# A change to a kernel

A Trainium2 kernel in Tile for eight cores. Each change is traced through the code before it is run; then its result is given, and at the end why.

## The inputs

From the reference program:

~~~python
kernel_name = 'mk_adaln_d1_jaxref_r4_e1a56e'
~~~

The reference program's inputs, by name, type and shape, before any split over the cores:

~~~text
L0_attn_x: bfloat16 [4, 2048, 256]
L0_attn_w_qkv: bfloat16 [256, 768]
L0_attn_w_proj: bfloat16 [256, 256]
L0_attn_b_proj: bfloat16 [256]
L0_ffn_gate_w: bfloat16 [8, 256]
L0_ffn_w_gate: bfloat16 [8, 256, 352]
L0_ffn_w_up: bfloat16 [8, 256, 352]
L0_ffn_w_down: bfloat16 [8, 352, 256]
L0_ffn_sw_gate: bfloat16 [256, 704]
L0_ffn_sw_up: bfloat16 [256, 704]
L0_ffn_sw_down: bfloat16 [704, 256]
L0_c: bfloat16 [4, 256]
L0_wmod: bfloat16 [256, 1536]
~~~

## The kernel

This version passes the check below.

~~~python
import numpy as np
import concourse.bass as bass
import concourse.tile as tile
from concourse import mybir
BF = mybir.dt.bfloat16
F32 = mybir.dt.float32
I32 = mybir.dt.int32
A = mybir.ActivationFunctionType
OP = mybir.AluOpType
AX = mybir.AxisListType
S, D, H, HD = 2048, 256, 16, 16
E, F, FS = 8, 352, 704
NF = 28
EF = E * F
EPS = 1e-5
SAFE = 60.0
def input_shard_spec():
    b = ("core_a", "core_b")
    return {"L0_attn_x": (b, None, None), "L0_c": (b, None)}
def _tables():
    import ml_dtypes
    bf = ml_dtypes.bfloat16
    inv = 1.0 / 10000.0 ** (np.arange(0, HD, 2, dtype=np.float32) / HD)
    p = np.arange(128)
    ropek = np.zeros((2, 128, 16, 3, 8), np.float32)
    ropeq = np.zeros((2, 128, 8, 3, 8), np.float32)
    mask = np.zeros((2, 128, 64), np.float32)
    nmask = np.zeros((2, 128, 2, 4, 128), np.float32)
    for c in range(2):
        for b in range(16):
            own = p < 64
            pos = 128 * b + 2 * (p % 64) + np.where(own, c, 1 - c)
            a = pos[:, None].astype(np.float32) * inv[None]
            ropek[c, :, b, 0], ropek[c, :, b, 1], ropek[c, :, b, 2] = np.cos(a), np.sin(a), -np.sin(a)
        for i in range(8):
            a = (256 * i + 2 * p + c)[:, None].astype(np.float32) * inv[None]
            ropeq[c, :, i, 0], ropeq[c, :, i, 1], ropeq[c, :, i, 2] = np.cos(a), np.sin(a), -np.sin(a)
        kpos = 2 * (p % 64) + np.where(p < 64, c, 1 - c)
        qpos = 2 * np.arange(64) + c
        mask[c] = np.where(kpos[:, None] <= qpos[None, :], 3e38, 0.0)
        for t in range(2):
            for b in range(4):
                qp = 256 * t + 2 * p + c
                nmask[c, :, t, b] = np.where(128 * b + kpos[None, :] <= qp[:, None], 0.0, -1e30)
    ropeq *= 0.25
    ident = np.eye(128, dtype=np.float32)
    tri = np.zeros((128, 8, 8), np.float32)
    for e in range(8):
        tri[:, e, :e] = 1.0
    return dict(
        ropek=ropek.reshape(2, 128, -1).astype(bf),
        ropeq=ropeq.reshape(2, 128, -1).astype(bf),
        mask=mask.astype(bf),
        nmask=nmask.reshape(2, 128, -1).astype(bf),
        identb=ident.astype(bf),
        identf=ident,
        tri=tri.reshape(128, 64),
    )
def kernel(tc, ins, outs):
    nc = tc.nc
    out = outs[0]
    T = {k: nc.inline_tensor(v, name=f"tbl_{k}") for k, v in _tables().items()}
    x, cvec, wmod_d = ins["L0_attn_x"], ins["L0_c"], ins["L0_wmod"]
    par = nc.sync.partition_id() % 2
    cdram = nc.dram_tensor("cdram", [5, 8, 256], BF)
    from contextlib import ExitStack
    with ExitStack() as st:
        con = st.enter_context(tc.sbuf_pool(name="con", bufs=1))
        wk = st.enter_context(tc.sbuf_pool(name="wk", bufs=2))
        ppool = st.enter_context(tc.sbuf_pool(name="pp", bufs=4))
        ps = st.enter_context(tc.psum_pool(name="ps", bufs=1))
        ET = mybir.EngineType
        GROUPS = [(0, 1), (2, 3), (4, 5), (6,), (7,)]
        pending = []
        def drain(keep=0):
            while len(pending) > keep:
                pending.pop(0)()
        def work(shape, dt=F32, name="work"):
            drain(2)
            return ps.tile(shape, dt, name=name, tag="work", bufs=3)
        identb = con.tile([128, 128], BF, name="identb")
        identf = con.tile([128, 128], F32, name="identf")
        xo = con.tile([128, 8, D], BF, name="xo")
        xt = con.tile([128, 8, D], BF, name="xt")
        xv = x[:, :, :].rearrange("o (i p two) d -> two p (o i) d", p=128, two=2)
        other = 1 - par
        def load_x(G):
            nc.sync.dma_start(out=xo[:, 2 * G:2 * G + 2, :], in_=xv[bass.ds(par, 1), :, 2 * G:2 * G + 2, :].squeeze(0))
            nc.sync.dma_start(out=xt[:, 2 * G:2 * G + 2, :], in_=xv[bass.ds(other, 1), :, 2 * G:2 * G + 2, :].squeeze(0))
        cT = con.tile([128, 2], BF, name="cT")
        wmod = con.tile([128, 2, 6 * D], BF, name="wmod", tag="wm")
        wmv = wmod_d[:, :].rearrange("(k p) n -> p k n", p=128)
        wqkv = con.tile([128, 2, 768], BF, name="wqkv")
        ropek = con.tile([128, 16, 3, 8], BF, name="ropek")
        ropeq = con.tile([128, 8, 3, 8], BF, name="ropeq")
        mask = con.tile([128, 64], BF, name="mask")
        nmask = con.tile([128, 2, 512], BF, name="nmask")
        kmax = con.tile([128, 1], F32, name="kmax")
        wproj = con.tile([128, 2, D], BF, name="wproj")
        bproj = con.tile([128, D], BF, name="bproj")
        gatew = con.tile([8, D], BF, name="gatew")
        tri = con.tile([128, 8, 8], F32, name="tri")
        wg = con.tile([128, 2, NF * 128], BF, name="wg")
        wu = con.tile([128, 2, NF * 128], BF, name="wu")
        wd = con.tile([128, NF, D], BF, name="wd")
        mhalf = con.tile([128, 4], F32, name="mhalf")
        th = con.tile([128, 2], F32, name="th")
        sc = con.tile([128, 2], BF, name="sc")
        modv = con.tile([128, 8], F32, name="modv")
        def load_early():
            load_x(0)
            with nc.allow_non_contiguous_dma(reason="256 elements"):
                nc.scalar.dma_start(out=cT[:], in_=cvec[0, :].rearrange("(k p) -> p k", p=128))
            nc.scalar.dma_start(out=wmod[:, :, 0:512], in_=wmv[:, :, 0:512])
            nc.scalar.dma_start(out=identb[:], in_=T["identb"][:, :])
            nc.scalar.dma_start(out=identf[:], in_=T["identf"][:, :])
            nc.sync.dma_start(out=wqkv[:], in_=ins["L0_attn_w_qkv"][:, :].rearrange("(k p) n -> p k n", p=128))
            nc.sync.dma_start(out=ropek[:].rearrange("p a b c -> p (a b c)"), in_=T["ropek"][bass.ds(par, 1), :, :].squeeze(0))
            nc.sync.dma_start(out=ropeq[:].rearrange("p a b c -> p (a b c)"), in_=T["ropeq"][bass.ds(par, 1), :, :].squeeze(0))
            nc.sync.dma_start(out=mask[:], in_=T["mask"][bass.ds(par, 1), :, :].squeeze(0))
            load_x(1)
            nc.sync.dma_start(out=wmod[:, :, 512:], in_=wmv[:, :, 512:])
            for G in range(2, 4):
                load_x(G)
            nc.sync.dma_start(out=nmask[:].rearrange("p a b -> p (a b)"), in_=T["nmask"][bass.ds(par, 1), :, :].squeeze(0))
            nc.sync.dma_start(out=wproj[:], in_=ins["L0_attn_w_proj"][:, :].rearrange("(k p) n -> p k n", p=128))
            nc.sync.dma_start(out=bproj[:], in_=ins["L0_attn_b_proj"][:].unsqueeze(0).to_broadcast([128, D]))
            nc.sync.dma_start(out=gatew[:], in_=ins["L0_ffn_gate_w"][:, :])
            nc.sync.dma_start(out=tri[:].rearrange("p a b -> p (a b)"), in_=T["tri"][:, :])
            for w, en, sn in ((wg, "L0_ffn_w_gate", "L0_ffn_sw_gate"), (wu, "L0_ffn_w_up", "L0_ffn_sw_up")):
                nc.sync.dma_start(out=w[:, :, EF:EF + FS], in_=ins[sn][:, :].rearrange("(k p) f -> p k f", p=128))
                for k in range(2):
                    nc.sync.dma_start(
                        out=w[:, k, 0:EF].rearrange("p (e f) -> p e f", e=E),
                        in_=ins[en][:, k * 128:(k + 1) * 128, :].rearrange("e p f -> p e f"),
                    )
            nc.sync.dma_start(
                out=wd[:, 0:22, :], in_=ins["L0_ffn_w_down"][:, :, :].rearrange("e f d -> (e f) d").rearrange("(t p) d -> p t d", p=128)
            )
            nc.sync.dma_start(out=wd[:, 22:27, :], in_=ins["L0_ffn_sw_down"][0:640, :].rearrange("(t p) d -> p t d", p=128))
            nc.sync.dma_start(out=wd[0:64, 27, :], in_=ins["L0_ffn_sw_down"][640:704, :])
        def mod_cols(dst, blocks):
            pm = work([128, 512], name="pm")
            for n, blk in enumerate(blocks):
                for k in range(2):
                    nc.tensor.matmul(pm[:, n:n + 1], lhsT=wmod[:, k, blk * 128:(blk + 1) * 128], rhs=sc[:, k:k + 1],
                                     start=(n == 0 and k == 0), stop=(k == 1), skip_group_check=True)
            nc.vector.tensor_copy(modv[:, dst:dst + 2], pm[:, 0:2])
            nc.vector.tensor_scalar_add(modv[:, dst + 2:dst + 4], pm[:, 2:4], 1.0)
        def mod_first():
            nc.scalar.activation(th[:], cT[:], A.Tanh, scale=0.5)
            nc.vector.tensor_scalar(out=th[:], in0=th[:], scalar1=0.5, scalar2=0.5, op0=OP.mult, op1=OP.add)
            nc.vector.tensor_tensor(out=sc[:], in0=th[:], in1=cT[:], op=OP.mult)
            mod_cols(0, (0, 1, 2, 3))
        qpad = [con.tile([128, 2, H, 32], BF, name=f"qpad{G}") for G in range(2)]
        kpad = [con.tile([128, 4, H, 32], BF, name=f"kpad{G}") for G in range(2)]
        KT = con.tile([128, 4, S], BF, name="KT")
        QT = con.tile([128, 4, 1024], BF, name="QT")
        V = [con.tile([128, 4, H, 32], BF, name=f"V{G}") for G in range(4)]
        def vpad(G):
            nc.gpsimd.memset(V[G][:, :, :, 16:32], 0.0)
            nc.gpsimd.memset(V[G][:, :, :, 16:17], 1.0)
        preps, posts, bulk = [], [], []
        def pads(G):
            nc.gpsimd.memset(kpad[G][:, :, :, 16:32], 0.0)
            nc.gpsimd.memset(kpad[G][:, :, :, 16:17], 1.0)
            nc.gpsimd.memset(qpad[G][:, :, :, 16:32], 0.0)
        gab = con.tile([128, 2, D], F32, name="gab")
        bg = con.tile([128, D], F32, name="bg")
        gT = con.tile([128, 2, 8], F32, name="gT")
        def setup2():
            mod_cols(4, (6, 7, 8, 9))
            yield 250
            pg = work([128, 2, D], name="pg")
            for k in range(2):
                for n, blk in enumerate((2, 5)):
                    nc.tensor.matmul(pg[:, n, :], lhsT=sc[:, k:k + 1].to_broadcast([128, 128]), rhs=wmod[:, k, blk * D:(blk + 1) * D],
                                     start=(n == 0 and k == 0), stop=(k == 1), skip_group_check=True)
            sgn = wk.tile([128, 2, D], F32, name="sgn", tag="f2k", bufs=3)
            mag = wk.tile([128, 2, D], F32, name="mag", tag="f2k", bufs=3)
            nc.vector.tensor_scalar(out=sgn[:], in0=pg[:], scalar1=0.0, scalar2=2.0, op0=OP.is_ge, op1=OP.mult)
            nc.vector.tensor_scalar_mul(mag[:], pg[:], -1.0)
            nc.vector.tensor_tensor(out=mag[:], in0=mag[:], in1=pg[:], op=OP.max)
            yield 500
            nc.vector.tensor_scalar_max(mag[:], mag[:], 0.25)
            nc.vector.scalar_tensor_tensor(out=gab[:], in0=sgn[:], scalar=-1.0, in1=mag[:], op0=OP.add, op1=OP.mult)
            nc.vector.tensor_scalar_mul(gab[:, 1, :], gab[:, 1, :], 0.5)
            yield 260
            for k in range(2):
                nc.gpsimd.tensor_tensor(out=wproj[:, k, :], in0=wproj[:, k, :], in1=gab[:, 0, :], op=OP.mult)
            yield 260
            nc.gpsimd.tensor_tensor(out=bg[:], in0=bproj[:], in1=gab[:, 0, :], op=OP.mult)
            yield 260
            for G in (2, 3):
                vpad(G)
                yield 260
            pgt = work([128, 2, 8], BF, name="pgt")
            for k in range(2):
                nc.tensor.transpose(pgt[:, k, :], gatew[:, k * 128:(k + 1) * 128], identb[0:8, 0:8])
            nc.vector.tensor_copy(gT[:], pgt[:])
            yield 100
        def ln_stats(tiles, tag):
            n = len(tiles)
            mv = wk.tile([128, n, 2], F32, name=f"mv_{tag}")
            for j, t in enumerate(tiles):
                s6 = wk.tile([128, 6], F32, name=f"s6_{tag}", bufs=4)
                nc.vector.bn_stats(s6[:], t)
                nc.vector.bn_aggr(mv[:, j, :], s6[:])
            rs = wk.tile([128, n], F32, name=f"rs_{tag}")
            nc.vector.tensor_scalar_add(rs[:], mv[:, :, 1], EPS)
            nc.gpsimd.tensor_tensor(out=rs[:], in0=rs[:], in1=mhalf[:, 0:n], op=OP.pow)
            return mv, rs
        def prep(G):
            act = G < 2
            srcs = [xo[:, 2 * G, :], xo[:, 2 * G + 1, :], xt[:, 2 * G, :], xt[:, 2 * G + 1, :]]
            if G == 0:
                mod_first()
            mv, rs = ln_stats(srcs, "a")
            xn = wk.tile([128, 4, D], BF, name="xn", tag="xn")
            yield 0
            for j in range(4):
                nc.vector.tensor_scalar(out=xn[:, j, :], in0=srcs[j], scalar1=mv[:, j, 0:1], scalar2=rs[:, j:j + 1], op0=OP.subtract, op1=OP.mult)
            yield 0
            hT = wk.tile([128, 2, 4, 128], BF, name="hT", bufs=1)
            for k in range(2):
                pt = work([128, 4, 128], BF, name="pt")
                for j in range(4):
                    nc.tensor.transpose(pt[:, j, :], xn[:, j, k * 128:(k + 1) * 128], identb[:])
                for par_ in range(2):
                    o_ = hT[:, k, :, par_ * 64:(par_ + 1) * 64]
                    i_ = pt[:, 2 * par_:2 * par_ + 2, :].rearrange("p i (a r) -> p (i a) r", a=2)
                    if par_ and act:
                        nc.scalar.activation(o_, i_, A.Identity, scale=modv[:, 2 + k:3 + k], bias=modv[:, k:k + 1])
                    else:
                        nc.vector.tensor_scalar(out=o_, in0=i_, scalar1=modv[:, 2 + k:3 + k], scalar2=modv[:, k:k + 1], op0=OP.mult, op1=OP.add)
                yield 300
            hTo = wk.tile([128, 2, 256], BF, name="hTo", bufs=1)
            nc.vector.tensor_copy(hTo[:].rearrange("p k (b r) -> p k b r", r=64), hT[:, :, :, 0:64])
            sqk = wk.tile([128, 4, H, 16], BF, name="sqk", tag="xn")
            sqq = wk.tile([128, 2, H, 16], BF, name="sqq", bufs=1)
            def rope(dst, ps_, tab, sq):
                if act:
                    raw = wk.tile([128, 256], BF, name="raw", bufs=3)
                    nc.scalar.copy(raw[:], ps_)
                    nc.scalar.activation(sq, ps_.rearrange("p (h d) -> p h d", h=H), A.Square)
                    ps_ = raw[:]
                src = ps_.rearrange("p (h t d) -> p h t d", h=H, t=2)
                t1 = wk.tile([128, H, 2, 8], BF, name="t1")
                t2 = wk.tile([128, H, 2, 8], BF, name="t2")
                nc.vector.tensor_tensor(out=t1[:].rearrange("p h t d -> p (h t) d"), in0=src.rearrange("p h t d -> p (h t) d"),
                                        in1=tab[:, 0:1, :].to_broadcast([128, 2 * H, 8]), op=OP.mult)
                nc.vector.tensor_tensor(out=t2[:, :, 0, :], in0=src[:, :, 1, :], in1=tab[:, 2:3, :].to_broadcast([128, H, 8]), op=OP.mult)
                nc.vector.tensor_tensor(out=t2[:, :, 1, :], in0=src[:, :, 0, :], in1=tab[:, 1:2, :].to_broadcast([128, H, 8]), op=OP.mult)
                nc.gpsimd.tensor_tensor(out=dst, in0=t1[:].rearrange("p h t d -> p h (t d)"), in1=t2[:].rearrange("p h t d -> p h (t d)"), op=OP.add)
            for b in range(4):
                pk = work([128, 512], name="pk")
                for k in range(2):
                    nc.tensor.matmul(pk[:], lhsT=hT[:, k, b, :], rhs=wqkv[:, k, 256:768], start=(k == 0), stop=(k == 1))
                rope(kpad[G % 2][:, b, :, 0:16], pk[:, 0:256], ropek[:, 4 * G + b, :, :], sqk[:, b])
                if act:
                    nc.scalar.copy(V[G][:, b, :, 0:16], pk[:, 256:512].rearrange("p (h d) -> p h d", h=H))
                else:
                    nc.vector.tensor_copy(V[G][:, b, :, 0:16], pk[:, 256:512].rearrange("p (h d) -> p h d", h=H))
                yield 430
            for t in range(2):
                pq = work([128, 256], name="pq")
                for k in range(2):
                    nc.tensor.matmul(pq[:], lhsT=hTo[:, k, t * 128:(t + 1) * 128], rhs=wqkv[:, k, 0:256], start=(k == 0), stop=(k == 1))
                rope(qpad[G % 2][:, t, :, 0:16], pq[:], ropeq[:, 2 * G + t, :, :], sqq[:, t])
                yield 220
            if not act:
                kp, qp = kpad[G % 2], qpad[G % 2]
                nc.gpsimd.tensor_tensor(out=sqk[:], in0=kp[:, :, :, 0:16], in1=kp[:, :, :, 0:16], op=OP.mult)
                nc.gpsimd.tensor_tensor(out=sqq[:], in0=qp[:, :, :, 0:16], in1=qp[:, :, :, 0:16], op=OP.mult)
            for b2 in range(2):
                pt = work([128, 4, 256], BF, name="ptk")
                for g in range(4):
                    for b in range(2):
                        nc.tensor.transpose(pt[:, g, b * 128:(b + 1) * 128], kpad[G % 2][:, 2 * b2 + b, 4 * g:4 * g + 4, :].rearrange("p h d -> p (h d)"), identb[:])
                d_ = KT[:, :, G * 512 + b2 * 256:G * 512 + (b2 + 1) * 256]
                if act and b2:
                    nc.scalar.copy(d_, pt[:])
                else:
                    nc.vector.tensor_copy(d_, pt[:])
                yield 430
            nrm = wk.tile([128, 6, H], F32, name="nrm", bufs=1)
            mxs = wk.tile([128, 1], F32, name="mxs")
            nc.vector.tensor_reduce(out=nrm[:, 0:4, :], in_=sqk[:], axis=AX.X, op=OP.add)
            pt = work([128, 4, 256], BF, name="ptq")
            for g in range(4):
                for t in range(2):
                    nc.tensor.transpose(pt[:, g, t * 128:(t + 1) * 128], qpad[G % 2][:, t, 4 * g:4 * g + 4, :].rearrange("p h d -> p (h d)"), identb[:])
            nc.vector.tensor_copy(QT[:, :, G * 256:(G + 1) * 256], pt[:])
            nc.vector.tensor_reduce(out=nrm[:, 4:6, :], in_=sqq[:], axis=AX.X, op=OP.add)
            if not act:
                nc.vector.tensor_scalar_mul(nrm[:, 4:6, :], nrm[:, 4:6, :], 16.0)
            nc.vector.tensor_reduce(out=mxs[:], in_=nrm[:].rearrange("p b h -> p (b h)"), axis=AX.X, op=OP.max)
            if G:
                nc.vector.tensor_tensor(out=mxs[:], in0=mxs[:], in1=kmax[:], op=OP.max)
            nc.vector.tensor_copy(kmax[:], mxs[:])
            yield 430
            pm = work([1, 128], name="pmx")
            nc.tensor.transpose(pm[:], mxs[:], identf[:])
            m2 = wk.tile([1, 1], F32, name="m2")
            nc.vector.tensor_reduce(out=m2[:], in_=pm[:], axis=AX.X, op=OP.max)
            fl = wk.tile([1, 1], I32, name="fl")
            nc.vector.tensor_scalar(out=fl[:], in0=m2[:], scalar1=4 * SAFE, scalar2=None, op0=OP.is_gt)
            yield 60
            flag = nc.values_load(fl[0:1, 0:1], engines=(ET.PE, ET.DVE), min_val=0, max_val=1)
            drain()
            with tc.If(flag > 0):
                shift(G)
        def shift(G):
            qp = qpad[G % 2]
            m = wk.tile([128, 2, H, 4], F32, name="rmax", bufs=1)
            for t in range(2):
                for g in range(4):
                    for c in range(G + 1):
                        s_ = [ps.tile([128, 512], F32, name="s", tag="s", bufs=4) for _ in range(4)]
                        for j in range(4):
                            nc.tensor.matmul(s_[j][:], lhsT=QT[32 * j:32 * j + 32, g, (2 * G + t) * 128:(2 * G + t + 1) * 128],
                                             rhs=KT[32 * j:32 * j + 32, g, c * 512:(c + 1) * 512], start=True, stop=True)
                            if c == G:
                                nc.vector.tensor_tensor(out=s_[j][:], in0=s_[j][:], in1=nmask[:, t, :], op=OP.add)
                            nc.vector.tensor_reduce(out=m[:, t, 4 * g + j, c:c + 1], in_=s_[j][:], axis=AX.X, op=OP.max)
            mr = wk.tile([128, 2 * H], F32, name="mr", bufs=1)
            nc.vector.tensor_reduce(out=mr[:], in_=m[:, :, :, 0:G + 1].rearrange("p t h c -> p (t h) c"), axis=AX.X, op=OP.max)
            for t in range(2):
                nc.vector.tensor_scalar_mul(qp[:, t, :, 16], mr[:, t * H:(t + 1) * H], -1.0)
            pt = work([128, 4, 256], BF, name="ptq")
            for g in range(4):
                for t in range(2):
                    nc.tensor.transpose(pt[:, g, t * 128:(t + 1) * 128], qp[:, t, 4 * g:4 * g + 4, :].rearrange("p h d -> p (h d)"), identb[:])
            nc.vector.tensor_copy(QT[:, :, G * 256:(G + 1) * 256], pt[:])
            nc.vector.memset(qp[:, :, :, 16:17], 0.0)
        def units(grp):
            tiles = GROUPS[grp]
            G = tiles[0] // 2
            nt = len(tiles)
            Q0 = tiles[0] * 128
            O = wk.tile([128, 2, D], BF, name="O")
            res = []
            def pair(gp):
                env = {}
                def score(s, g, c0, blk, q0, n):
                    for j in range(4):
                        nc.tensor.matmul(s[j][:, c0:c0 + n], lhsT=KT[32 * j:32 * j + 32, g, blk * 128:(blk + 1) * 128],
                                         rhs=QT[32 * j:32 * j + 32, g, q0:q0 + n], start=True, stop=True, skip_group_check=True)
                def banks():
                    return [ps.tile([128, 512], F32, name="s", tag="s", bufs=4) for _ in range(4)]
                def av_blocks(P, parts):
                    if "av" not in env:
                        env["av"] = ps.tile([128, 2, 256], F32, name="av", tag="av", bufs=1)
                        env["seen"] = set()
                    for g, c0, blk, q, n in parts:
                        for j in range(4):
                            nc.tensor.matmul(env["av"][32 * j:32 * j + 32, g % 2, q:q + n], lhsT=V[blk // 4][:, blk % 4, 4 * g + j, :],
                                             rhs=P[:, j, c0:c0 + n], start=j not in env["seen"], stop=False, skip_group_check=True)
                            env["seen"].add(j)
                def full(parts):
                    d = {}
                    n = nt * 128
                    def qk():
                        d["s"] = banks()
                        for i, (g, blk) in enumerate(parts):
                            score(d["s"], g, i * n, blk, Q0, n)
                        d["P"] = ppool.tile([128, 4, 512], BF, name="P")
                    def ex(j):
                        nc.scalar.activation(d["P"][:, j, :], d["s"][j][:], A.Exp)
                    def av():
                        av_blocks(d["P"], [(g, i * n, blk, 0, n) for i, (g, blk) in enumerate(parts)])
                    return qk, ex, None, av
                def mul_mask(v):
                    m = mask[:].unsqueeze(1).unsqueeze(1).to_broadcast([128, v.shape[1], v.shape[2], 64])
                    nc.vector.tensor_tensor(out=v, in0=v, in1=m, op=OP.min)
                def diag1(g):
                    d = {}
                    def qk():
                        d["s"] = s = banks()
                        score(s, g, 0, 4 * G + 1, Q0 + 64, 192)
                        score(s, g, 192, 4 * G, Q0, 256)
                        d["P"] = ppool.tile([128, 4, 512], BF, name="P")
                    def ex(j):
                        nc.scalar.activation(d["P"][:, j, 0:448], d["s"][j][:, 0:448], A.Exp)
                    def fix():
                        mul_mask(d["P"][:, :, 0:384].rearrange("p j (b c) -> p j b c", b=2)[:, :, :, 0:64])
                    def av():
                        av_blocks(d["P"], [(g, 0, 4 * G + 1, 64, 192), (g, 192, 4 * G, 0, 256)])
                    return qk, ex, fix, av
                def diag2(ti, q):
                    d = {}
                    A_ = 2 * ti
                    def qk():
                        d["s"] = s = banks()
                        for g in (0, 1):
                            score(s, 2 * gp + g, 192 * g, A_ + 1, ti * 128 + 64, 64)
                            score(s, 2 * gp + g, 192 * g + 64, A_, ti * 128, 128)
                        d["P"] = ppool.tile([128, 4, 512], BF, name="P")
                    def ex(j):
                        nc.scalar.activation(d["P"][:, j, 0:384], d["s"][j][:, 0:384], A.Exp)
                    def fix():
                        for g in (0, 1):
                            mul_mask(d["P"][:, :, 192 * g:192 * g + 128].rearrange("p j (b c) -> p j b c", b=2))
                    def av():
                        av_blocks(d["P"], [z for g in (0, 1) for z in ((2 * gp + g, 192 * g, A_ + 1, q + 64, 64), (2 * gp + g, 192 * g + 64, A_, q, 128))])
                        N = nt * 128
                        oT = wk.tile([128, 2, 256], BF, name="oT")
                        nc.vector.tensor_copy(oT[:, :, 0:N], env["av"][:, :, 0:N])
                        def norm():
                            pn = work([128, 2, 2, 4, 32], BF, name="pn")
                            for t in range(nt):
                                for g in (0, 1):
                                    nc.tensor.transpose(pn[:, t, g, :, :].rearrange("p h d -> p (h d)"), oT[:, g, t * 128:(t + 1) * 128], identb[:])
                            rec = wk.tile([128, 2, 8, 1], F32, name="rec")
                            pv = pn[:].rearrange("p t g h d -> p t (g h) d")
                            nc.vector.reciprocal(rec[:, 0:nt], pv[:, 0:nt, :, 16:17])
                            nc.vector.tensor_tensor(out=O[:, 0:nt, 128 * gp:128 * gp + 128].rearrange("p t (h d) -> p t h d", h=8),
                                                    in0=pv[:, 0:nt, :, 0:16], in1=rec[:, 0:nt].to_broadcast([128, nt, 8, 16]), op=OP.mult)
                            yield 250
                        posts.append(norm())
                    return qk, ex, fix, av
                g0, g1 = 2 * gp, 2 * gp + 1
                if nt == 2:
                    for g in (g0, g1):
                        for u in range(2 * G):
                            res.append(full([(g, 2 * u), (g, 2 * u + 1)]))
                    res.append(diag1(g0))
                    res.append(diag1(g1))
                    res.append(diag2(tiles[1], 128))
                else:
                    nb = 2 * tiles[0]
                    for g in (g0, g1):
                        for u in range(nb // 4):
                            res.append(full([(g, 4 * u + i) for i in range(4)]))
                    if nb % 4:
                        res.append(full([(g, nb - 2 + i) for g in (g0, g1) for i in range(2)]))
                    res.append(diag2(tiles[0], 0))
            pair(0)
            pair(1)
            return O, res
        sink = {}
        def post(grp, O):
            tiles = GROUPS[grp]
            nt = len(tiles)
            N = nt * 128
            last = grp == len(GROUPS) - 1
            OT = wk.tile([128, 2, 256], BF, name="OT")
            pt = work([128, 2, 256], BF, name="po")
            for k in range(2):
                for t in range(nt):
                    nc.tensor.transpose(pt[:, k, t * 128:(t + 1) * 128], O[:, t, k * 128:(k + 1) * 128], identb[:])
            nc.vector.tensor_copy(OT[:, :, 0:N], pt[:, :, 0:N])
            xb = wk.tile([128, 2, D], F32, name="xb", bufs=1)
            for t in range(nt):
                nc.gpsimd.tensor_tensor(out=xb[:, t, :], in0=xo[:, tiles[t], :], in1=bg[:], op=OP.add)
            yield 250
            pp_ = work([128, 2, 256], name="pp")
            for t in range(nt):
                for k in range(2):
                    nc.tensor.matmul(pp_[:, t, :], lhsT=OT[:, k, t * 128:(t + 1) * 128], rhs=wproj[:, k, :], start=(t == 0 and k == 0), stop=(k == 1), skip_group_check=True)
            x1 = wk.tile([128, 2, D], F32, name="x1")
            nc.vector.tensor_tensor(out=x1[:, 0:nt], in0=pp_[:, 0:nt], in1=xb[:, 0:nt], op=OP.add)
            mv, rs = ln_stats([x1[:, t, :] for t in range(nt)], f"b{nt}")
            yield 430
            xn = wk.tile([128, 2, D], F32, name="xn2", tag="f2k", bufs=3)
            for t in range(nt):
                nc.vector.tensor_scalar(out=xn[:, t, :], in0=x1[:, t, :], scalar1=mv[:, t, 0:1], scalar2=rs[:, t:t + 1], op0=OP.subtract, op1=OP.mult)
            yield 0
            pt = work([128, 2, 256], name="px")
            for k in range(2):
                for t in range(nt):
                    nc.tensor.transpose(pt[:, k, t * 128:(t + 1) * 128], xn[:, t, k * 128:(k + 1) * 128], identf[:])
            h32 = wk.tile([128, 2, 256], F32, name="h32", tag="f2k", bufs=3)
            hb = wk.tile([128, 2, 256], BF, name="hb")
            for k in range(2):
                nc.vector.tensor_scalar(out=h32[:, k, 0:N], in0=pt[:, k, 0:N], scalar1=modv[:, 6 + k:7 + k], scalar2=modv[:, 4 + k:5 + k], op0=OP.mult, op1=OP.add)
            if last:
                nc.vector.tensor_copy(hb[:, :, 0:N], h32[:, :, 0:N])
            else:
                nc.gpsimd.tensor_copy(hb[:, :, 0:N], h32[:, :, 0:N])
            sink[grp] = d = dict(x1=x1, hb=hb)
            yield 430
            pl = work([128, 2, 8], name="pl")
            for t in range(nt):
                for k in range(2):
                    nc.tensor.matmul(pl[:, t, :], lhsT=h32[:, k, t * 128:(t + 1) * 128], rhs=gT[:, k, :], start=(t == 0 and k == 0), stop=(k == 1), skip_group_check=True)
            mx = wk.tile([128, 2], F32, name="mx")[:, 0:nt]
            nc.vector.tensor_reduce(out=mx, in_=pl[:, 0:nt], axis=AX.X, op=OP.max)
            lg = wk.tile([128, 2, 8], F32, name="lg")[:, 0:nt]
            nc.vector.tensor_tensor(out=lg, in0=pl[:, 0:nt], in1=mx.unsqueeze(2).to_broadcast([128, nt, 8]), op=OP.subtract)
            yield 100
            nc.scalar.activation(lg, lg, A.Exp)
            sm = wk.tile([128, 2], F32, name="sm")[:, 0:nt]
            nc.vector.tensor_reduce(out=sm, in_=lg, axis=AX.X, op=OP.add)
            nc.vector.reciprocal(sm, sm)
            pr = wk.tile([128, 2, 8], F32, name="pr")[:, 0:nt]
            nc.vector.tensor_tensor(out=pr, in0=lg, in1=sm.unsqueeze(2).to_broadcast([128, nt, 8]), op=OP.mult)
            cnt = wk.tile([128, 2, 8], F32, name="cnt")[:, 0:nt]
            gt = wk.tile([128, 2, 8, 8], F32, name="gt", bufs=1)[:, 0:nt]
            eq = wk.tile([128, 2, 8, 8], F32, name="eq", bufs=1)[:, 0:nt]
            oth = pr.unsqueeze(2).to_broadcast([128, nt, 8, 8])
            me = pr.unsqueeze(3).to_broadcast([128, nt, 8, 8])
            nc.vector.tensor_tensor(out=gt, in0=oth, in1=me, op=OP.is_gt)
            nc.vector.tensor_tensor(out=eq, in0=oth, in1=me, op=OP.is_equal)
            nc.vector.tensor_tensor(out=eq, in0=eq, in1=tri[:].unsqueeze(1).to_broadcast([128, nt, 8, 8]), op=OP.mult)
            nc.vector.tensor_tensor(out=gt, in0=gt, in1=eq, op=OP.add)
            nc.vector.tensor_reduce(out=cnt, in_=gt, axis=AX.X, op=OP.add)
            yield 0
            cw = wk.tile([128, 2, 8], F32, name="cw")
            nc.vector.scalar_tensor_tensor(out=cw[:, 0:nt], in0=cnt, scalar=1.5, in1=pr, op0=OP.is_lt, op1=OP.mult)
            nc.vector.tensor_reduce(out=sm, in_=cw[:, 0:nt], axis=AX.X, op=OP.add)
            nc.vector.tensor_scalar(out=sm, in0=sm, scalar1=1e-20, scalar2=0.4, op0=OP.add, op1=OP.mult)
            nc.vector.reciprocal(sm, sm)
            nc.vector.tensor_tensor(out=cw[:, 0:nt], in0=cw[:, 0:nt], in1=sm.unsqueeze(2).to_broadcast([128, nt, 8]), op=OP.mult)
            yield 0
            pc = work([8, 256], name="pc")
            for t in range(nt):
                nc.tensor.transpose(pc[:, t * 128:(t + 1) * 128], cw[:, t, :], identf[:])
            cb = wk.tile([8, 256], BF, name="cb")
            nc.vector.tensor_copy(cb[:, 0:N], pc[:, 0:N])
            yield 150
            Cb = wk.tile([128, E, 256], BF, name="Cb", bufs=1)
            if last:
                for e4 in range(2):
                    pb = work([128, 4, 128], name="pb")
                    for i in range(4):
                        e = 4 * e4 + i
                        nc.tensor.matmul(pb[:, i, :], lhsT=identb[0:8, e:e + 1].to_broadcast([8, 128]), rhs=cb[:, 0:N], start=(i == 0), stop=True, skip_group_check=True)
                    nc.scalar.copy(Cb[:, 4 * e4:4 * e4 + 4, 0:N], pb[:])
                    yield 220
            else:
                nc.sync.dma_start(out=cdram[grp, :, 0:N], in_=cb[:, 0:N])
                nc.sync.dma_start(out=Cb[:, :, 0:N], in_=cdram[grp, :, 0:N].unsqueeze(0).to_broadcast([128, E, N]))
            d["Cb"] = Cb
            if not last:
                bulk.append(ffn(grp))
        hF = con.tile([128, NF, 256], BF, name="hF")
        hs = con.tile([128, E, 2, 256], BF, name="hs")
        FORD = list(range(22, 28)) + list(range(22))
        def batches(nt):
            if nt == 2:
                return [(f,) for f in FORD]
            return [(22, 23), (24, 25), (26,), (27,)] + [(f, f + 1) for f in range(0, 22, 2)]
        def segs(f):
            r = f * 128
            while r < (f + 1) * 128:
                e = r // F
                r2 = min((e + 1) * F, (f + 1) * 128)
                if r - f * 128 == 32:
                    r2 = min(r2, r + 32)
                yield e, r - f * 128, r2 - f * 128
                r = r2
        def gu_mm(gu, fs, N, hb):
            first = True
            for i, f in enumerate(fs):
                n = 64 if f == 27 else 128
                c = slice(i * N, (i + 1) * N)
                for k in range(2):
                    nc.tensor.matmul(gu[0:n, 0, c], lhsT=wg[:, k, f * 128:f * 128 + n], rhs=hb[:, k, 0:N], start=first, stop=(k == 1), skip_group_check=True)
                    first = False
                for e, a0, a1 in (segs(f) if f < 22 else [(None, 0, n)]):
                    for k in range(2):
                        nc.tensor.matmul(gu[a0:a1, 1, c], lhsT=wu[:, k, f * 128 + a0:f * 128 + a1], rhs=hb[:, k, 0:N] if e is None else hs[:, e, k, 0:N],
                                         start=False, stop=(k == 1), skip_group_check=True)
        def gu_act(gu, fs, N, copy_u=False):
            n = 64 if fs[0] == 27 else 128
            W = N * len(fs)
            tt = wk.tile([128, 256], BF, name="tt", bufs=3)
            nc.scalar.activation(tt[0:n, 0:W], gu[0:n, 0, 0:W], A.Tanh, scale=0.5)
            u = gu[0:n, 1, 0:W]
            if copy_u:
                uc = wk.tile([128, 256], BF, name="uc", tag="raw", bufs=3)
                nc.scalar.copy(uc[0:n, 0:W], u)
                u = uc[0:n, 0:W]
            aa = wk.tile([128, 256], BF, name="aa", bufs=3)
            nc.vector.scalar_tensor_tensor(out=aa[0:n, 0:W], in0=tt[0:n, 0:W], scalar=1.0, in1=gu[0:n, 0, 0:W], op0=OP.add, op1=OP.mult)
            m = len(fs)
            nc.vector.tensor_tensor(out=hF[0:n, fs[0]:fs[0] + m, 0:N], in0=aa[0:n, 0:W].rearrange("p (m n) -> p m n", m=m),
                                    in1=u.rearrange("p (m n) -> p m n", m=m), op=OP.mult)
        def down(y, f, t, first, stop):
            n = 64 if f == 27 else 128
            nc.tensor.matmul(y, lhsT=hF[0:n, f, t * 128:(t + 1) * 128], rhs=wd[0:n, f, :], start=first, stop=stop, skip_group_check=True)
        def scale_h(e, N, hb, Cb, eng):
            eng.tensor_tensor(out=hs[:, e, :, 0:N], in0=hb[:, :, 0:N], in1=Cb[:, e:e + 1, 0:N].to_broadcast([128, 2, N]), op=OP.mult)
        def finish_o(o, y, x1, t, eng):
            yg = wk.tile([128, D], F32, name="yg")
            nc.vector.tensor_tensor(out=yg[:], in0=y[:], in1=gab[:, 1, :], op=OP.mult)
            eng.tensor_tensor(out=o[:, t, :], in0=yg[:], in1=x1[:, t, :], op=OP.add)
        later = []
        def ffn(grp):
            nt = len(GROUPS[grp])
            N = nt * 128
            d = sink[grp]
            x1, hb, Cb = d["x1"], d["hb"], d["Cb"]
            e = 0
            for i, fs in enumerate(batches(nt)):
                while e < 8 and (i * (3 - nt)) >= 2 + int(2.75 * e):
                    scale_h(e, N, hb, Cb, nc.gpsimd)
                    e += 1
                gu = work([128, 2, 256], name="gu")
                gu_mm(gu, fs, N, hb)
                pending.append(lambda gu=gu, fs=fs: gu_act(gu, fs, N))
                yield 430
            yield None
            drain()
            o = wk.tile([128, 2, D], BF, name="o")
            for t in range(nt):
                y = work([128, 256], name="y")
                for i, f in enumerate(FORD):
                    down(y[:], f, t, i == 0, i == NF - 1)
                    if i % 4 == 3:
                        yield 430
                finish_o(o, y, x1, t, nc.gpsimd)
            later.append([3, lambda: send(grp, o)])
        every = con.tile([128, 8, 2, D], BF, name="every", tag="wm")
        ov = out[:, :, :].rearrange("b (i p two) d -> p b two i d", p=128, two=2)
        def send(grp, o):
            tiles = GROUPS[grp]
            nt = len(tiles)
            last = grp == len(GROUPS) - 1
            ev = every[:, :, 0:nt, :].rearrange("p r t d -> p r (t d)") if nt == 2 else wk.tile([128, E, 256], BF, name="Cb", bufs=1)[:] if last else every[:, :, 0, :]
            with tc.collective(replica_groups=[list(range(8))], shared_outs=[ev], sems=1) as cc:
                (recv,) = cc.sems
                cc.remote_dma_broadcast_einops(ev, o[:, 0:nt, :].rearrange("p t d -> p (t d)"), remote_sem=recv, repeat="R p f -> S p R f")
                cc.wait_inc(recv, 16, acquire=[ev])
            for r in range(8):
                (nc.scalar if last and r % 2 else nc.sync).dma_start(
                    out=ov[:, r // 2, r % 2, tiles[0]:tiles[0] + nt, :], in_=ev[:, r, :].rearrange("p (t d) -> p t d", t=nt))
        def ffn_last(grp, rest):
            N = 128
            d = sink[grp]
            x1, hb = d["x1"], d["hb"]
            o = wk.tile([128, 2, D], BF, name="o")
            y = None
            lag = []
            for i, fs in enumerate(batches(1)):
                if i < 4:
                    next(rest, None)
                    next(rest, None)
                if i == 4:
                    for _ in rest:
                        pass
                    for e in range(8):
                        scale_h(e, N, hb, d["Cb"], nc.vector if e < 3 or e % 2 else nc.gpsimd)
                gu = ps.tile([128, 2, 256], F32, name="gul", tag="s", bufs=4)
                gu_mm(gu, fs, N, hb)
                gu_act(gu, fs, N, True)
                lag.append(fs)
                if i == 6:
                    y = work([128, 256], name="y")
                while y is not None and len(lag) > 3:
                    for f0 in lag.pop(0):
                        down(y[:], f0, 0, f0 == FORD[0], False)
            for fs in lag:
                for f0 in fs:
                    down(y[:], f0, 0, False, f0 == FORD[-1])
            finish_o(o, y, x1, 0, nc.vector)
            send(grp, o)
        def run(gen):
            for _ in gen:
                pass
        credit = [0.0]
        SLOT = 1400
        def pull(q):
            while q:
                try:
                    return next(q[0])
                except StopIteration:
                    q.pop(0)
            return None
        def slot(n_prep=1):
            for it in list(later):
                it[0] -= 1
                if it[0] <= 0:
                    later.remove(it)
                    it[1]()
            credit[0] = min(credit[0] + SLOT, SLOT)
            for q in (preps,) * n_prep + (posts,):
                c = pull(q)
                if c is not None:
                    credit[0] -= c
            n = 0
            while credit[0] > 0 and n < 3 and len(pending) < 2:
                c = pull(bulk)
                if c is None:
                    break
                credit[0] -= c
                n += 1
        with tc.manual_schedule(engines={ET.PE, ET.Activation, ET.DVE, ET.Pool}):
            load_early()
            nc.gpsimd.memset(mhalf[:], -0.5)
            pads(0)
            vpad(0)
            run(prep(0))
            pads(1)
            preps.append(prep(1))
            pull(preps)
            pull(preps)
            vpad(1)
            waiting = []
            bulk.append(setup2())
            for grp in range(len(GROUPS)):
                O, us = units(grp)
                def start_post(grp=grp, O=O):
                    posts.append(post(grp, O))
                for i, (qk, ex, fix, av) in enumerate(us):
                    qk()
                    drain()
                    for j in range(4):
                        ex(j)
                    if fix:
                        fix()
                    if len(waiting) > 1:
                        waiting.pop(0)()
                    slot(3 if grp == 0 else 2 - i % 2 if grp == 1 else 1)
                    done = av
                    if i == len(us) - 1:
                        def done(av=av, sp=start_post):
                            av()
                            sp()
                    waiting.append(done)
                while preps:
                    drain()
                    slot()
                if grp < 2:
                    preps.append(prep(grp + 2))
            while waiting:
                waiting.pop(0)()
            while len(posts) > 1:
                drain()
                slot()
            while len(bulk) > 1:
                drain()
                pull(bulk)
                pull(bulk)
            rest = posts.pop(0)
            for _ in range(4):
                drain()
                next(rest)
                for _ in range(2):
                    pull(bulk)
            while bulk:
                drain()
                pull(bulk)
                pull(bulk)
            drain()
            for it in later:
                it[1]()
            ffn_last(len(GROUPS) - 1, rest)
~~~

## The check

Each version is built for the chip and then run in the instruction-level simulator with its race detector on. The run must end, and the outputs must be finite and agree with the reference within bounds. A version can fail by a data race, a semaphore race, a deadlock, NaN or inf, wrong values, a read of memory that it has not written, or a refusal by the build. The simulator fills memory that was never written with NaN and refuses most reads of bytes that still belong to an earlier tile. Tile gives a tile its slot at its first write; tiles of one tag take their slots in the order in which the code first writes them, while other ready work may be reordered; a deadlock over slots is found when the kernel is built.

## Change 1, to the kernel above

~~~diff
--- before.py
+++ after.py
@@ -587,7 +587,11 @@
             nc.vector.tensor_tensor(out=yg[:], in0=y[:], in1=gab[:, 1, :], op=OP.mult)
             eng.tensor_tensor(out=o[:, t, :], in0=yg[:], in1=x1[:, t, :], op=OP.add)
         later = []
+        tail = []
         def ffn(grp):
+            if tail:
+                yield from ffn_tail(grp)
+                return
             nt = len(GROUPS[grp])
             N = nt * 128
             d = sink[grp]
@@ -626,7 +630,7 @@
             for r in range(8):
                 (nc.scalar if last and r % 2 else nc.sync).dma_start(
                     out=ov[:, r // 2, r % 2, tiles[0]:tiles[0] + nt, :], in_=ev[:, r, :].rearrange("p (t d) -> p t d", t=nt))
-        def ffn_last(grp, rest):
+        def ffn_tail(grp):
             N = 128
             d = sink[grp]
             x1, hb = d["x1"], d["hb"]
@@ -634,23 +638,24 @@
             y = None
             lag = []
             for i, fs in enumerate(batches(1)):
-                if i < 4:
-                    next(rest, None)
-                    next(rest, None)
                 if i == 4:
-                    for _ in rest:
-                        pass
-                    for e in range(8):
-                        scale_h(e, N, hb, d["Cb"], nc.vector if e < 3 or e % 2 else nc.gpsimd)
+                    while "Cb" not in d:
+                        yield 0
+                if i >= 4:
+                    while d.setdefault("e", 0) < min(8, i // 2 + 2 if i > 4 else 3):
+                        e = d["e"]
+                        scale_h(e, N, hb, d["Cb"], nc.vector if e < 3 else nc.gpsimd)
+                        d["e"] += 1
                 gu = ps.tile([128, 2, 256], F32, name="gul", tag="s", bufs=4)
                 gu_mm(gu, fs, N, hb)
                 gu_act(gu, fs, N, True)
                 lag.append(fs)
-                if i == 6:
+                if i == 5:
                     y = work([128, 256], name="y")
                 while y is not None and len(lag) > 3:
                     for f0 in lag.pop(0):
                         down(y[:], f0, 0, f0 == FORD[0], False)
+                yield 430
             for fs in lag:
                 for f0 in fs:
                     down(y[:], f0, 0, False, f0 == FORD[-1])
@@ -731,19 +736,20 @@
                 slot()
             while len(bulk) > 1:
                 drain()
-                pull(bulk)
-                pull(bulk)
-            rest = posts.pop(0)
-            for _ in range(4):
-                drain()
-                next(rest)
-                for _ in range(2):
-                    pull(bulk)
-            while bulk:
-                drain()
+                pull(posts)
                 pull(bulk)
                 pull(bulk)
             drain()
+            tail.append(1)
+            rest = posts.pop(0)
+            last = ffn_tail(len(GROUPS) - 1)
+            while bulk:
+                next(rest, None)
+                pull(bulk)
+                pull(bulk)
             for it in later:
                 it[1]()
-            ffn_last(len(GROUPS) - 1, rest)
+            while len(GROUPS) - 1 not in sink:
+                next(rest)
+            for _ in last:
+                next(rest, None)
~~~

### Trace

1. The hunks, in order.
- `tail = []`, and `ffn` delegates to `ffn_tail` when `tail` is non-empty. This is tested at a generator's first `next`.
- `ffn_last(grp, rest)` becomes the generator `ffn_tail(grp)`.
- Its loop no longer drives `rest`. At `i == 4` it yields until `d["Cb"]` exists, `scale_h` is spread over batches through `d["e"]`, `y` (tag "work", 3 slots) comes at `i == 5`, and `yield 430` ends each batch. It uses tags "s" (4 PSUM slots), "raw", "tt", "aa", and buffers hs and hF.
- The driver's `while len(bulk) > 1` gains `pull(posts)`. `tail.append(1)` follows, then `while bulk` with `next(rest, None)` and no `drain()`, the `later` sends, the `sink` loop, and `for _ in last`.
- No semaphore, shape or table changes.

2. `ffn_tail` names. `sink[grp]` is read at the generator's first `next`. `while len(GROUPS) - 1 not in sink: next(rest)` runs before `for _ in last`, so `d`, `x1` and `hb` exist. `d["Cb"]` is set by post(4) after its `pb` copies. Each `yield 0` is followed by `next(rest, None)`, so the wait ends.

3. `scale_h` schedule. At i=4 the bound is min(8,3)=3, so e=0,1,2 are scaled. At i=5 it is 4, at i=6 it is 5, at i=8 it is 6, at i=10 it is 7, at i=12 it is 8. Batch i=4 holds f=0,1, columns 0–255, so e=0. Batch i=5 holds f=2,3, columns 256–511, so e=0,1. Batch i=14 holds f=20,21, so e=7. At batch i the top expert is about (256(i-3)-1)//352: i=8 gives 3 (needs 4, has 6), i=11 gives 5 (needs 6, has 7), i=12 gives 6, i=13 gives 7 (needs 8, has 8). Every hs block is written before it is read.

4. Does ffn(3) take the tail path? `pull` pops a finished generator and at once calls `next` on the following one. When ffn(2) ends, ffn(3) starts in the same call, with `tail` still empty, and so stays ordinary. The branch inside `ffn` is idle in that case.

5. Removed `drain()` in `while bulk`. With gu tiles A, B, C pending, a post step's `work` drains to two and frees A. The post's tile is read within its own step, so the next gu can take its slot. At most two undrained gu tiles plus one live tile fit in 3 slots. ffn's `y` follows a full `drain()`. This closes on `drain(2)` in `work`.

6. `pull(posts)` inside `while len(bulk) > 1`: what does post(4) write there, and which slots does it need? After `while len(posts) > 1`, posts holds only post(4). The `pull` that exhausted the last norm also gave post(4) its first `next`, up to `yield 250`. The first new `pull(posts)` therefore runs its second step: `x1 = wk.tile([128, 2, D], F32, name="x1")`, written by `nc.vector.tensor_tensor(out=x1[:, 0:nt], in0=pp_...)`.
   Pool wk has bufs=2, and x1 passes no `bufs`, so there are two slots. Groups 0 to 4 write x1 in that order, so group 4 needs group 2's slot. Group 2's x1 is last read in `finish_o`: `eng.tensor_tensor(out=o[:, t, :], in0=yg[:], in1=x1[:, t, :], op=OP.add)`, at the end of ffn(2). Group 3's x1 is also live until ffn(3) ends.

7. Is ffn(2) unfinished on entering the loop? Count slots.
   Units per group are 6, 14, 22, 14, 16. An av lags two units, so post(0) gets its first step in group 1's slot 2. It has 8 yields and ends in slot 10, which appends ffn(0).
   An nt=2 ffn has 28 gu pulls, at most two per slot because of `len(pending) < 2`: 14 slots. Then `yield None` breaks one slot. Then come 14 down yields at no more than three per slot, with the end in the fifth such slot. Each ffn takes about 19.7 slots at best, so three take about 59.
   Available from group 1's slot 10: 4 + 22 + 14 + 16, plus 2 in the `len(posts) > 1` loop, make 58. Group 2 also pays for prep(3) and post(1): a slot with costs 430 and 430 leaves 540 of credit, two pulls go to -320, and the next slot starts with less credit. The true need is thus likely above 59.

8. Is ffn(3) queued as well? post(3) starts in group 4's slot 2 and ends in slot 10, appending ffn(3). So bulk is [ffn(2), ffn(3)], length 2, and the loop body runs. In the old driver post(4) got no step until `len(bulk) > 1` failed, that is until ffn(2) had emitted both `finish_o` calls. That ordering has been removed.

9. Follow the cycle. `tc.manual_schedule` names PE, Activation, DVE and Pool, so these engines take instructions in traced order. DVE reaches group 4's x1 write, which waits for the release of group 2's x1. The release needs Pool's add in ffn(2)'s `finish_o`. That add needs `yg`, written by `nc.vector.tensor_tensor(out=yg[:], ...)`, which is traced later on the same DVE queue, behind the blocked write. Reordering cannot help, since both instructions belong to a manually ordered engine. The Trainium skill's PSUM page also has the VectorE queue as strict FIFO, so the later instruction cannot overtake in hardware.

10. Remaining places. post(4)'s hb also has two slots and needs group 2's, but its write comes two steps later. If the loop ran ten times or more, post(4) would be exhausted and popped, and `posts.pop(0)` would fail on an empty list. By step 7 the leftover is in the region of ten to twenty pulls, so this is possible but not sure. Trace order would put that Python error ahead of scheduling. About 14 downs less what the last slots consume points to fewer than ten trips.
   Cb has one slot: post(4)'s ACT copy may precede ffn(3)'s last Pool `scale_h` in the trace, but those reads wait on no later ACT instruction, so no cycle shows there.

11. Weighing. The x1 slot cycle is met whenever bulk holds two entries at the tail loop, which the counts give. It is independent of timing and is found when slots are assigned in the build. An empty `posts` is the lesser rival. The forecast is a deadlock over the two x1 slots, between post(4) and ffn(2).

Verdict before the run: it deadlocks (chance of passing: 8 in 100).

### Result

The version deadlocked.

~~~text
concourse.bass_interp.DeadlockException: Deadlock detected!
Tile x1_5985 (needed by I-5986, InstTensorTensor from kernel.py::462) is waiting for a slot of tag 'x1' (without tag= or offset=, a tile's tag is its name) of pool 'wk' (bufs=2); all of that tag's slots are held by x1_4163, x1_5091.
Tile gu_6017 (needed by I-6018, InstMatmult from kernel.py::559) is waiting for a slot of tag 'work' of pool 'ps' (bufs=3); all of that tag's slots are held by gu_6007, pp_5982, y_5954.
If the tiles on a line above must be live at the same time, raise bufs= for their tag or give some of them another tag.
Core 0, ins I-5989, InstBNStats from kernel.py::207 deadlocked waiting for instruction I-5986, InstTensorTensor from kernel.py::462 to complete in instruction I-5989
Core 0, ins I-5990, InstBNStatsAggregate from kernel.py::208 deadlocked waiting for instruction I-5989, InstBNStats from kernel.py::207 to complete in instruction I-5990
Core 0, ins I-5992, InstTensorScalarPtr from kernel.py::210 deadlocked waiting for instruction I-5990, InstBNStatsAggregate from kernel.py::208 to complete in instruction I-5992
Core 0, ins I-5993, InstTensorTensor from kernel.py::211 deadlocked waiting for instruction I-5992, InstTensorScalarPtr from kernel.py::210 to complete in instruction I-5993
Core 0, ins I-6003, InstTensorScalarPtr from kernel.py::467 deadlocked waiting for instruction I-5993, InstTensorTensor from kernel.py::211 to complete in instruction I-6003
Core 0, ins I-6003, InstTensorScalarPtr from kernel.py::467 deadlocked waiting for instruction I-5986, InstTensorTensor from kernel.py::462 to complete in instruction I-6003
Core 0, ins I-6003, InstTensorScalarPtr from kernel.py::467 deadlocked waiting for instruction I-5990, InstBNStatsAggregate from kernel.py::208 to complete in instruction I-6003
Core 0, ins I-6003, InstTensorScalarPtr from kernel.py::467 deadlocked waiting for instruction I-5992, InstTensorScalarPtr from kernel.py::210 to start in instruction I-6003
[cut]
~~~

## Why change 1 failed

Another version passed the same check. Against the failing version:

~~~diff
--- before.py
+++ after.py
@@ -176,8 +176,8 @@
                 for n, blk in enumerate((2, 5)):
                     nc.tensor.matmul(pg[:, n, :], lhsT=sc[:, k:k + 1].to_broadcast([128, 128]), rhs=wmod[:, k, blk * D:(blk + 1) * D],
                                      start=(n == 0 and k == 0), stop=(k == 1), skip_group_check=True)
-            sgn = wk.tile([128, 2, D], F32, name="sgn", tag="f2k", bufs=3)
-            mag = wk.tile([128, 2, D], F32, name="mag", tag="f2k", bufs=3)
+            sgn = wk.tile([128, 2, D], F32, name="sgn", tag="f2k", bufs=2)
+            mag = wk.tile([128, 2, D], F32, name="mag", tag="f2k", bufs=2)
             nc.vector.tensor_scalar(out=sgn[:], in0=pg[:], scalar1=0.0, scalar2=2.0, op0=OP.is_ge, op1=OP.mult)
             nc.vector.tensor_scalar_mul(mag[:], pg[:], -1.0)
             nc.vector.tensor_tensor(out=mag[:], in0=mag[:], in1=pg[:], op=OP.max)
@@ -458,11 +458,11 @@
             for t in range(nt):
                 for k in range(2):
                     nc.tensor.matmul(pp_[:, t, :], lhsT=OT[:, k, t * 128:(t + 1) * 128], rhs=wproj[:, k, :], start=(t == 0 and k == 0), stop=(k == 1), skip_group_check=True)
-            x1 = wk.tile([128, 2, D], F32, name="x1")
+            x1 = wk.tile([128, nt, D], F32, name=f"x1_{nt}")
             nc.vector.tensor_tensor(out=x1[:, 0:nt], in0=pp_[:, 0:nt], in1=xb[:, 0:nt], op=OP.add)
             mv, rs = ln_stats([x1[:, t, :] for t in range(nt)], f"b{nt}")
             yield 430
-            xn = wk.tile([128, 2, D], F32, name="xn2", tag="f2k", bufs=3)
+            xn = wk.tile([128, 2, D], F32, name="xn2", tag="f2k", bufs=2)
             for t in range(nt):
                 nc.vector.tensor_scalar(out=xn[:, t, :], in0=x1[:, t, :], scalar1=mv[:, t, 0:1], scalar2=rs[:, t:t + 1], op0=OP.subtract, op1=OP.mult)
             yield 0
@@ -470,7 +470,7 @@
             for k in range(2):
                 for t in range(nt):
                     nc.tensor.transpose(pt[:, k, t * 128:(t + 1) * 128], xn[:, t, k * 128:(k + 1) * 128], identf[:])
-            h32 = wk.tile([128, 2, 256], F32, name="h32", tag="f2k", bufs=3)
+            h32 = wk.tile([128, 2, 256], F32, name="h32", tag="f2k", bufs=2)
             hb = wk.tile([128, 2, 256], BF, name="hb")
             for k in range(2):
                 nc.vector.tensor_scalar(out=h32[:, k, 0:N], in0=pt[:, k, 0:N], scalar1=modv[:, 6 + k:7 + k], scalar2=modv[:, 4 + k:5 + k], op0=OP.mult, op1=OP.add)
~~~

The message's first pair is the fault: `x1_5985`, needed by I-5986, waits for a slot held by `x1_4163` and `x1_5091`. `x1 = wk.tile([128, 2, D], F32, name="x1")` has the pool's two slots, and groups write it in order, so group 4 needs group 2's slot.

The added `pull(posts)` inside `while len(bulk) > 1` makes DVE reach group 4's write before ffn(2) has emitted its last `finish_o`. That Pool add reads group 2's x1 and needs `yg`, a later instruction on the same manually ordered DVE queue. Neither can go first. The rule comes from the code (`tc.manual_schedule`, two slots) and the message. The `gu_6017` line follows from it: `y_5954` is freed only by that blocked `yg`. The old loop pulled only bulk until ffn(2) had ended.

The repair's `name=f"x1_{nt}"` cures it: groups 0 to 2 share tag x1_2, groups 3 and 4 share x1_1, so group 4 finds a free slot. x1 grows from 4096 to 6144 bytes per partition, and `tag="f2k", bufs=2` gives back 2048.

On a chip. The build stops while the instructions are being ordered, so no program exists and nothing reaches a chip.

The trace in hindsight. The forecast was right, and for the right cause. Steps 6, 8 and 9 decided it.

Two statements are false. Step 10: "in the region of ten to twenty pulls". The ids fit three pulls: eight downs fill 5994 to 6001, and `finish_o` likely takes 6004 to 6006, just before `gu_6007`. So ffn(2) ended on the loop's second trip. Step 8's "post(4) got no step" is too strong: in the old driver too, post(4) took its first step in `while len(posts) > 1`, as step 6 says, and only its second step, the x1 write, was held back.

That settles step 10's doubt: posts was not emptied. The repair shown leaves the loop and `posts.pop(0)` alone, and it passed, so its `posts.pop(0)` found an entry. Step 4's claim that ffn(3) starts in the pull that ends ffn(2) fits the ids too.

Step 7's slot totals are estimates; the `while preps` loops add no slots, since each prep ends within its group's units. The direction held by a narrow margin.

To carry over. When a driver loop under a manual schedule starts pulling one generator earlier, count the live tiles of each tag it writes, and check whether the slot's last reader depends on an instruction traced later on the same engine.
